# A change to a kernel

A Trainium2 kernel in Tile. Each change is traced through the code before it is run; then its result is given, and at the end why.

## The inputs

The reference program's inputs, by name, type and shape:

~~~text
x: float32 [4, 32, 128, 128]
L0_conv_key_w: float32 [1, 16, 16, 9, 2]
L0_conv_key_skip_w: float32 [1, 16]
L0_conv_key_skip_b: float32 [16]
L0_conv_query_w: float32 [1, 16, 16, 9, 2]
L0_conv_query_skip_w: float32 [1, 16]
L0_conv_query_skip_b: float32 [16]
L0_conv_value_w: float32 [1, 16, 16, 9, 2]
L0_conv_value_skip_w: float32 [1, 16]
L0_conv_value_skip_b: float32 [16]
L0_conv_proj_w: float32 [16, 1, 32, 17, 2]
L0_conv_proj_skip_w: float32 [16, 1]
L0_conv_proj_skip_b: float32 [1]
L0_conv_norm1_g: float32 [1]
L0_conv_norm1_b: float32 [1]
L0_conv_attn_norm_g: float32 [1]
L0_conv_attn_norm_b: float32 [1]
L0_conv_norm2_g: float32 [1]
L0_conv_norm2_b: float32 [1]
L0_conv_mixer_w1: float32 [1, 1, 32, 17, 2]
L0_conv_mixer_skip_w1: float32 [1, 1]
L0_conv_mixer_skip_b1: float32 [1]
L0_conv_mixer_norm_g1: float32 [1]
L0_conv_mixer_norm_b1: float32 [1]
L0_conv_mixer_w2: float32 [1, 1, 32, 17, 2]
L0_conv_mixer_skip_w2: float32 [1, 1]
L0_conv_mixer_skip_b2: float32 [1]
L0_conv_mixer_norm_g2: float32 [1]
L0_conv_mixer_norm_b2: float32 [1]
L0_conv_mixer_out_g: float32 [1]
L0_conv_mixer_out_b: float32 [1]
L0_ffn_W: float32 [128, 128]
L0_ffn_V: float32 [128, 128]
L0_ffn_gamma: float32 [128]
L0_ffn_beta: float32 [128]
L1_conv_bias: float32 [1, 32, 1, 1]
L1_conv_up_filter: float32 [1, 1, 12, 12]
L1_conv_dn_filter: float32 [1, 1, 12, 12]
L1_ffn_W: float32 [128, 128]
L1_ffn_V: float32 [128, 128]
L1_ffn_gamma: float32 [128]
L1_ffn_beta: float32 [128]
~~~

## The kernel

This version passes the check below. Parts that the changes do not touch are left out, as marked.

~~~python
from contextlib import ExitStack, contextmanager
import numpy as np
import concourse.bass as bass
import concourse.tile as tile
from concourse import mybir
from concourse._compat import with_exitstack
from concourse.masks import make_identity
F32 = mybir.dt.float32
AF = mybir.ActivationFunctionType
ALU = mybir.AluOpType
AX = mybir.AxisListType
PSUM = bass.MemoryType.PSUM
P = 128
NB, NT = 4, 32
NH = 16
KH, KW = 32, 17
# ... lines 17 to 153 left out
HEAD_VECTORS = [
    "query_skip_w", "key_skip_w", "value_skip_w", "proj_skip_w",
    "query_skip_b", "key_skip_b", "value_skip_b",
]
SCALARS = [
    "proj_skip_b", "norm1_g", "norm1_b", "attn_norm_g", "attn_norm_b", "norm2_g", "norm2_b",
# ... lines 160 to 163 left out
N_SC = len(HEAD_VECTORS) * NH + len(SCALARS) + NT
C_E = 0
C_DW = C_E + 130
C_CR = C_DW + 96
C_SW = C_CR + 128
# ... lines 169 to 172 left out
C_DCM = C_SIG + 1
C_ID = C_DCM + 1
C_BO = C_ID + 32
C_TW = C_BO + 128
C_TP = C_TW + KW
C_HP = C_TP + 1
C_DB = C_HP + 1
C_N = C_DB + NB
# ... lines 181 to 183 left out
W_N = 5248
def _constants():
    c = np.zeros((P, C_N), np.float64)
    h = np.arange(128)
    kh = np.arange(-16, 16)
    kw = np.arange(KW)
    eh = np.exp(-2j * np.pi * np.outer(h, kh) / 128) / 128
    ew = np.exp(-2j * np.pi * np.outer(h, kw) / 128) / 128
    h2 = np.arange(64)
    k64 = np.arange(-32, 32)
    k33 = np.arange(33)
    c33 = np.where((k33 == 0) | (k33 == 32), 1.0, 2.0)
    rows = np.exp(2j * np.pi * k64 * (h2[:, None, None] / 64 - h[None, :, None] / 128)).sum(-1) / 128
# ... lines 197 to 204 stand in the diff
    c[:, C_CR : C_CR + 64] = cols.real
    c[:, C_CR + 64 : C_CR + 128] = -cols.imag
    twice = np.where(kw == 0, 1.0, 2.0)[:, None]
    sw = twice * np.exp(2j * np.pi * np.outer(kw, h) / 128)
    sh = np.exp(2j * np.pi * np.outer(kh, h) / 128)
    c[0:32, C_EH2 : C_EH2 + 128] = sh.real
    c[32:64, C_EH2 : C_EH2 + 128] = -sh.imag
    c[64:128, C_EH2 : C_EH2 + 128] = c[0:64, C_EH2 : C_EH2 + 128]
    c[:, C_SIG] = 1.0
    c[:, C_TW : C_TW + KW] = twice[:, 0]
    c[:, C_HP] = 1.0
    c[0::32, C_HP] = 0.5
    for b in range(NB):
        o = 32 * b
        c[o : o + KW, C_SW : C_SW + 128] = sw.real
        c[o : o + KW, C_SW + 128 : C_SW + 256] = sw.imag
# ... lines 221 to 224 left out
        c[o : o + 32, C_DB + b] = 1.0
        c[o, C_DCM] = 1.0
        c[o : o + 32, C_ID : C_ID + 32] = np.eye(32)
        c[o : o + 32, C_BO + o : C_BO + o + 32] = 1.0
        c[o : o + KW, C_TP] = twice[:, 0]
    return np.ascontiguousarray(c.astype(np.float32))
# ... lines 231 to 243 left out
):
    nc = tc.nc
    mm = nc.tensor.matmul
    tt = nc.vector.tensor_tensor
    stt = nc.vector.scalar_tensor_tensor
    ts = nc.vector.tensor_scalar
    keep = ctx.enter_context(tc.tile_pool(name="keep", bufs=1))
    l0 = ctx.enter_context(ExitStack())
    first = l0.enter_context(tc.tile_pool(name="first", bufs=1))
    small = l0.enter_context(tc.tile_pool(name="small0", bufs=3))
    XA = keep.tile([P, NB, NT, P], F32, name="XA")
    WXY = keep.tile([P, 4 * P * TP * NB + 2048], F32, name="WXY")
    WX = WXY[:, : 4 * P * TP * NB].rearrange("p (o h n) -> p o h n", o=4, h=P)
    cst = first.tile([P, C_N], F32, name="cst")
    sc = keep.tile([P, N_SC], F32, name="sc")
    fw = keep.tile([P, 2, 258], F32, name="fw")
    ident = keep.tile([P, P], F32, name="ident")
    make_identity(nc, ident)
    mean_mat = keep.tile([P, P], F32, name="mean_mat")
    nc.vector.memset(mean_mat, 1.0 / P)
# ... lines 264 to 271 left out
    def head(name):
        o = HEAD_VECTORS.index(name) * NH
        return sc[:, o : o + NH]
    def scalar(name):
        o = len(HEAD_VECTORS) * NH + SCALARS.index(name)
        return sc[:, o : o + 1]
    def token_bias(t):
        o = len(HEAD_VECTORS) * NH + len(SCALARS) + t
        return sc[:, o : o + 1]
    def per_head(v):
        return v.unsqueeze(2).broadcast_to([P, NH, NT])
    def per_token(v):
        return v.unsqueeze(1).broadcast_to([P, NH, NT])
    def halves(n, k):
        e = [n * i // k for i in range(k + 1)]
        return [slice(a, b) for a, b in zip(e, e[1:])]
    dcm = cst[:, C_DCM : C_DCM + 1]
# ... lines 289 to 294 left out
    def rsqrt_of(pool, o, v, eps, n):
        e, q, d = (pool.tile([P, NT], F32, tag=f"rq_{k}", name=f"rq_{k}")[:, :n] for k in "eqd")
        nc.vector.tensor_scalar_add(e, v, eps)
        nc.scalar.activation(q, e, AF.Sqrt)
        nc.vector.reciprocal(o, q)
        stt(d, o, -0.5, o, ALU.mult, ALU.mult)
        tt(d, d, e, ALU.mult)
        stt(o, d, 1.5, o, ALU.add, ALU.mult)
# ... lines 303 to 322 left out
    class Inputs:
# ... lines 324 to 333 left out
        def prepare(self):
# ... lines 335 to 337 left out
        def normalised(self, t, r, n, vector=True):
            xn = self.wk.tile([P, NB, P], F32, tag="xn", name="xn")
            for b in range(NB):
                if vector and b % 2 == 0:
                    ts(xn[:, b, :], XA[:, b, t, :], r(b), n(b), ALU.mult, ALU.add)
                else:
                    nc.scalar.activation(xn[:, b, :], XA[:, b, t, :], AF.Identity, bias=n(b), scale=r(b))
            return xn
        def turn(self, xn):
            p = self.ps_t.tile([P, NB, P], F32, tag=self.tags[0], name="ps_xt")
            for b in range(NB):
                nc.tensor.transpose(p[:, b, :], xn[:, b, :], ident)
            return p
        def transposed(self, xn):
            return self.turned(self.turn(xn))
        def turned(self, p):
            xt = self.wk.tile([P, NB, P], F32, tag="xt", name="xt")
            nc.scalar.copy(xt, p)
            return xt
        def multiply(self, t, xt):
            self.held[t] = self.ps_w.tile([P, NB, P], F32, tag=self.tags[1], name="ps_wx")
            mm(self.held[t], self.t[:, 0, :], xt, start=True, stop=True)
        def product_stats(self, t):
            nc.vector.bn_stats(self.stats[:, t, :], self.held[t].rearrange("p b w -> p (b w)"))
        def product_copy(self, t):
            j = t % TP * NB
            nc.scalar.copy(WX[:, t // TP, :, j : j + NB], self.held[t].rearrange("p b w -> p w b"))
# ... lines 365 to 368 left out
    def forward_cols(a1, n, ps):
        p = ps.tile([P, 512], F32, tag="big", name="ps_pf")[:, : 2 * n].rearrange("p (r n) -> p r n", r=2)
        dr, di, ndi = (cst[:, C_DW + 32 * i : C_DW + 32 * i + 32] for i in range(3))
        for out_, w, part, first_ in ((0, dr, 0, True), (0, ndi, 1, False), (1, di, 0, True), (1, dr, 1, False)):
            for b in range(NB):
                mm(p[32 * b : 32 * b + 32, out_, :], w, a1(part, b), start=first_, stop=not first_)
        return p
    def inverse_columns(g, ps, sb):
        p1 = [ps.tile([P, 4, P], F32, tag=f"inv1{k}", name="ps_inv1") for k in range(2)]
        for i in range(4):
            for k in range(2):
                for b in (0, 2, 1, 3):
                    q = slice(32 * b, 32 * b + 32)
                    mm(p1[b // 2][64 * (b % 2) : 64 * (b % 2) + 64, i, :], g(q, i, 1 - k),
                       cst[q, C_SW + 128 * k : C_SW + 128 * k + 128], start=(k == 0), stop=(k == 1))
            if i % 2 == 1:
                yield None
        Q = [sb.tile([P, 4, P], F32, tag=f"invq{k}", name="invq") for k in range(2)]
        for k in range(2):
            nc.scalar.copy(Q[k], p1[k])
            yield Q
    def inverse_rows(Q, b0, ps):
        out_ = []
        for b in (b0, b0 + 1):
            q = slice(64 * (b % 2), 64 * (b % 2) + 64)
            p2 = ps.tile([P, 512], F32, tag="big", name="ps_inv2").rearrange("p (i w) -> p i w", w=P)
            mm(p2, cst[q, C_EH2 : C_EH2 + 128], Q[b0 // 2][q], start=True, stop=True)
# ... lines 396 to 398 left out
    def in_order(*more):
        traced = nc.cur_bb.bb.instructions
        n, last = len(traced), {}
        yield
        E = mybir.EngineType
        for i in traced[n:]:
            if i.engine in (E.PE, E.DVE, E.Activation, E.Pool, *more):
                if i.engine in last:
                    tc.add_manual_dep(
                        i, last[i.engine].name,
                        mybir.DependencyInfo(mybir.DependencyClass.NoSync, mybir.DependencyReason.DATA),
                        reason="in_order")
                last[i.engine] = i
# ... lines 412 to 420 left out
    ones_sq = mw.tile([P, P], F32, name="ones_sq")
    nc.vector.memset(ones_sq, 1.0)
    att = l0.enter_context(ExitStack())
    aw = att.enter_context(tc.tile_pool(name="attw", bufs=1))
    KQ, WQ = 16, 9
    MQ = KQ * WQ
    HB = 16
    Drep = WXY[:, 0:4352].rearrange("p (g k r j w) -> p g k r j w", k=8, r=2, j=4, w=KW)
    Mrep = WXY[:, 4352:5504].rearrange("p (g k r m) -> p g k r m", k=8, r=2, m=MQ // 8)
    m1T = WXY[:, 5504:6592].rearrange("p (a b c) -> p a b c", b=KH, c=KW)
    Frep = WXY[:, 6592:10944].rearrange("p (b k r j w) -> p b k r j w", b=NB, k=8, r=2, j=4)
    CTbd = WXY[:, 10944:11072]
    PTs = WXY[:, 11072:12096].rearrange("p (a b c) -> p a b c", b=4, c=P)
# ... lines 434 to 444 stand in the diff
    tm = WXY[:, 16384 : 16384 + 8 * MQ].rearrange("p (g r m) -> p g r m", g=4, r=2)
    early = ExitStack()
    psa = early.enter_context(tc.tile_pool(name="psa", bufs=2, space=PSUM))
    psb = early.enter_context(tc.tile_pool(name="psb", bufs=3, space=PSUM))
# ... lines 449 to 455 stand in the diff
    Wv = WXY[:H, : 6 * KH * NH].rearrange("p (w r k) -> p w r k", w=3, r=2)
    skips = wp.tile([P, 4], F32, name="skips")
    def load(b, t0):
        nc.sync.dma_start(XA[:, b, t0 : t0 + TC, :], x[b, t0 : t0 + TC].rearrange("t h w -> h t w"))
    load(0, 0)
    load(0, TC)
    nc.scalar.dma_start(W.rearrange("p w r k -> p (w r k)"), spec[:, W_QA:W_VA])
    nc.sync.dma_start(cst[:, :C_SW], consts[:, :C_SW])
    for v in range(4):
        nc.gpsimd.dma_start(skips[:, v : v + 1], scal[v * NH : v * NH + NH].unsqueeze(0).broadcast_to([8, NH]))
    load(0, 2 * TC)
    load(0, 3 * TC)
    taps_in = []
# ... lines 469 to 475 left out
    nc.sync.dma_start(cst[:, C_SW:], consts[:, C_SW:])
# ... lines 477 to 479 left out
    nc.gpsimd.memset(CTbd, 0.0)
    nc.gpsimd.tensor_copy(rep4, cst[:, C_ID : C_ID + 32].unsqueeze(1).broadcast_to([P, 4, 32]))
    dram = early.enter_context(tc.tile_pool(name="replicas", bufs=1, space=bass.MemoryType.DRAM))
    def weights():
        mw_, mp_ = skips[:, 2:3], skips[:, 3:4]
        def hermitian(wr, wi, d, dm):
            tt(d, wr[:, 31:0:-1], wr[:, 1:], ALU.subtract)
# ... lines 487 to 491 left out
        def turned_weights(w, n, name):
            p = big(name).rearrange("p (a w) -> p a w", w=H)
            for r in range(2):
                for j in range(n):
                    nc.tensor.transpose(p[:, n * r + j], w[:, r, P * j : P * j + P], ident[0:H, 0:H])
            return p[:, : 2 * n]
        def mirrors(p, w, n):
            for r in range(2):
                for j in range(n):
                    nc.tensor.transpose(p[:, n * r + j : n * r + j + 1], w[0:1, r, P * j : P * j + P], ident[0:1, 0:1])
        def real_weights(w, m, n):
            tt(w[:, :n, 0], w[:, :n, 0], m[:, :n], ALU.add)
            tt(w[:, n:, 0], w[:, n:, 0], m[:, n:], ALU.subtract)
            ts(w[:, :, 0], w[:, :, 0], 0.5, None, ALU.mult)
            return w[:, :n], w[:, n:]
        def everywhere(t, dst, name):
            n = t.shape[1]
            d = dram.tile([NH, 8, n], F32, name=name)
            nc.sync.dma_start(d.rearrange("h k n -> k h n"), t)
            for h in range(4):
                nc.sync.dma_start(dst[32 * h : 32 * h + 32],
                                  d[h::4].rearrange("g k n -> g (k n)").unsqueeze(0).broadcast_to([32, 4, 8 * n]))
        QK = wp.tile([P, 2, 4, WQ], F32, name="QK")
        m = wp.tile([P, 2, 4], F32, name="mQK")
        pm_ = big("ps_mir")
        for i in range(2):
            p = turned_weights(W[:, 2 * i], 2, "ps_qk")
            mirrors(pm_[:, 4 * i : 4 * i + 4], W[:, 2 * i + 1], 2)
            nc.scalar.copy(QK[:, i], p[:, :, :WQ])
        nc.scalar.copy(m, pm_[:, :8].rearrange("p (i a) -> p i a", i=2))
# ... lines 522 to 525 left out
        stt(t1, qr, sq, kr, ALU.add, ALU.mult)
        tt(t2, qi, ki, ALU.mult)
        tt(t1, t1, t2, ALU.add)
        stt(Mx[:, 0:2], qr, sk, t1, ALU.mult, ALU.add)
        stt(t1, qr, sq, ki, ALU.add, ALU.mult)
        stt(t2, kr, sk, qi, ALU.add, ALU.mult)
        tt(Mx[:, 2:4], t1, t2, ALU.subtract)
# ... lines 533 to 542 left out
        yield True
        hermitian(Wv[:, 2, 0].rearrange("p (k h) -> p k h", h=NH), Wv[:, 2, 1].rearrange("p (k h) -> p k h", h=NH),
# ... lines 545 to 555 left out
        (vr, vi), (pr, pi) = real_weights(VP[:, 0], mv, 4), (VP[:, 1, :4], VP[:, 1, 4:])
# ... lines 557 to 584 left out
    def filters():
# ... lines 586 to 591 left out
        for k in range(2):
# ... lines 593 to 600 left out
            nc.vector.tensor_reduce(rsum, F, AX.X, ALU.add)
            rows = small_([n, n, 2], "frows")
            tt(rows, ident[0:n, 0:n].unsqueeze(2).broadcast_to([n, n, 2]),
               rsum.unsqueeze(1).broadcast_to([n, n, 2]), ALU.mult)
            yield True
            p = big("ps_f")
            mm(p[:n, 0:24], ones_sq[0:n, 0:n], fsq[:, 0:2, :].rearrange("p a b -> p (a b)"), start=True, stop=True)
            mm(p[:n, 24 : 24 + 2 * n], ones_sq[0:n, 0:n], rows.rearrange("p a b -> p (a b)"), start=True, stop=True)
            sums = small_([n, 24 + 2 * n], "sums")
            nc.vector.tensor_copy(sums, p[:n, : 24 + 2 * n])
            yield True
            total = small_([n, 2], "total")
            nc.vector.tensor_reduce(total, sums[:, :24].rearrange("p (a b) -> p a b", a=2), AX.X, ALU.add)
            bound = small_([n, 1], "bound")
            tt(bound, total[:, 0:1], total[:, 0:1], ALU.mult)
            stt(bound, bound, FILTER_TOL * FILTER_TOL, total[:, 1:2], ALU.mult, ALU.mult)
            d = small_([n, 2, 12], "fd")
            tt(d, rsum.unsqueeze(2).broadcast_to([n, 2, 12]), sums[:, :12].unsqueeze(1).broadcast_to([n, 2, 12]),
               ALU.mult)
            stt(d, F, total[:, 0:1], d, ALU.mult, ALU.subtract)
            tt(d, d, d, ALU.mult)
            ts(d, d, bound, None, ALU.is_le)
            nc.vector.tensor_reduce(ok[:n, 2 + k : 3 + k], d.rearrange("p r b -> p (r b)"), AX.X, ALU.add)
            yield True
# ... lines 625 to 627 left out
            nc.vector.reciprocal(total[:, 0:1], total[:, 0:1])
# ... lines 629 to 642 left out
            yield True
        nc.gpsimd.dma_start(hankel[:, P - 1 - PAD : P + PAD], taps)
        yield True
    with (
        tc.tile_pool(name="a1", bufs=2) as a1p,
        tc.tile_pool(name="sco", bufs=1) as sp,
    ):
        rv4 = WXY[:, 17536:18048].rearrange("p (b q t) -> p b q t", b=NB, q=4)
        factors = {}
        def stats(k, n):
            b, t0 = k // 2, HB * (k % 2)
            m = n * HB
            st = a1p.tile([P, NT, 6], F32, name="st")[:, :m]
            for i in range(m):
                nc.vector.bn_stats(st[:, i, :], XA[:, b, t0 + i, :])
                if i % 4 == 3:
                    yield True
            mean, var, r, nmr = (sm([P, NT], f"p1_{k}")[:, :m] for k in "mvrn")
            row_stats(st, m, mean, var)
            rsqrt_of(a1p, r, var, 1e-6, m)
            stt(nmr, mean, -1.0, r, ALU.mult, ALU.mult)
            tt(var, var, r, ALU.mult)
            tt(rv4[:, b, :, t0 : t0 + m], var.unsqueeze(1).broadcast_to([P, 4, m]),
               r.unsqueeze(1).broadcast_to([P, 4, m]), ALU.mult)
            for j in range(n):
                q = slice(HB * j, HB * j + HB)
                factors[k + j] = r[:, q], nmr[:, q]
            yield True
        def normalise(k, images):
            b, t0 = k // 2, HB * (k % 2)
            r, nmr = factors[k]
            for i in images:
                u = XA[:, b, t0 + i, :]
                if i % 8 not in (1, 4, 6):
                    nc.scalar.activation(u, u, AF.Identity, bias=nmr[:, i : i + 1], scale=r[:, i : i + 1])
                else:
                    ts(u, u, r[:, i : i + 1], nmr[:, i : i + 1], ALU.mult, ALU.add)
        def transform(k):
            b, t0 = k // 2, HB * (k % 2)
            if t0 == 0:
                pfs[b] = ps1.tile([P, NT, 16], F32, tag="pf", name="ps_pf")
            A1 = a1p.tile([P, HB, 130], F32, name="A1")
            normalise(k, range(0, 3))
            for n, j in enumerate(range(0, HB, 3)):
                m = min(3, HB - j)
                normalise(k, range(j + 3, min(j + 6, HB)))
# ... lines 689 to 698 stand in the diff
                for g in range(4):
                    half, r = divmod(g, 2)
                    w = (di if r else dr) if part == 0 else (dr if r else ndi)
# ... lines 702 to 713 stand in the diff
            nc.sync.dma_start(normed[n0 : n0 + HB].rearrange("n h w -> h n w"), XA[:, b, t0 : t0 + HB, :])
            yield True
        def scores(b):
            FF = sp.tile([P, 2, 16, NT], F32, tag="KM", name="FF")
            Fe, F4 = FF[:, 0], FF[:, 1]
            nc.scalar.copy(Fe.rearrange("p k t -> p t k"), pfs.pop(b))
            nc.vector.transpose(F4.rearrange("p k w -> p (k w)"), Fe.rearrange("p k t -> p (k t)"))
            yield True
            for g in range(4):
                half, r = divmod(g, 2)
                q = slice(32 * g, 32 * g + 32)
                p = big("ps_fr")[:, : 16 * KW].rearrange("p (k w) -> p k w", w=KW)
                mm(p, rep4[q].rearrange("p h s -> p (h s)"), F4[q, :, :KW], start=True, stop=True)
                nc.scalar.copy(Frep[:, b, :, r, 2 * half : 2 * half + 2].rearrange("p k j w -> p j k w"),
                               p.rearrange("p (j k) w -> p j k w", k=8))
                if g % 2 == 1:
                    yield True
            FK = sp.tile([P, 2, MQ], F32, tag="FK", name="FK")
# ... lines 732 to 734 left out
            KM = sp.tile([P, 4, 2, MQ], F32, tag="KM", name="KM")
            def times(o, x_, r):
                tt(o.rearrange("p g (k m) -> p g k m", k=8), Mrep[:, :, :, x_],
                   FK[:, r].rearrange("p (k m) -> p k m", k=8).unsqueeze(1).broadcast_to([P, 4, 8, MQ // 8]), ALU.mult)
            times(KM[:, :, 0], 0, 0)
            times(KM[:, :, 1], 0, 1)
            yield True
            p = big("ps_fq")
            for k in range(3):
                nc.tensor.transpose(p[:96, 32 * k : 32 * k + 32], fk[0:32, 96 * k : 96 * k + 96], ident[0:32, 0:32])
            FQ = sp.tile([96, 3, 32], F32, tag="FQ", name="FQ")
            nc.scalar.copy(FQ, p[:96, :96].rearrange("p (k t) -> p k t", k=3))
            times(tm[:, :, 0], 1, 1)
            times(tm[:, :, 1], 1, 0)
            yield True
            tt(KM[:, :, 0], KM[:, :, 0], tm[:, :, 0], ALU.subtract)
            tt(KM[:, :, 1], KM[:, :, 1], tm[:, :, 1], ALU.add)
            yield True
            KT = sp.tile([96, 3, 4, P], F32, tag="KT", name="KT")
            keys[0] = KT
            for k in range(3):
                p = big("ps_kt").rearrange("p (g n) -> p g n", g=4)
                for g in range(4):
                    nc.tensor.transpose(p[:96, g], KM[:, g].rearrange("p r m -> p (r m)")[:, 96 * k : 96 * k + 96], ident)
# ... lines 759 to 774 stand in the diff
        for k in range(2):
            for _ in stats(k, 1):
# ... lines 777 to 862 stand in the diff
    psm = mixing.enter_context(tc.tile_pool(name="psm", bufs=4, space=PSUM))
    squares = late.tile([P, NT], F32, name="squares")
    junk = late.tile([P, 512], F32, name="junk")
    pms = {}
    def mix(k):
        pms[k] = psm.tile([P, 512], F32, tag="pm", name="pm")
        mm(pms[k], CTbd, XR[:, 4 * k : 4 * k + 4, :].rearrange("p h w -> p (h w)"), start=True, stop=True)
    def mix_copy(k):
        nc.scalar.copy(XR[:, 4 * k : 4 * k + 4, :].rearrange("p h w -> p (h w)"), pms[k])
        if (4 * k + 4) % ROWS == 0:
            h = slice(4 * k + 4 - ROWS, 4 * k + 4)
            nc.sync.dma_start(mixed[:, h, :], XR[:, h, :])
    def mix_square(k):
        nc.scalar.activation(junk, pms.pop(k), AF.Square, accum_out=squares[:, k : k + 1])
    FmT = late.tile([P, 2 * KH, KW], F32, name="FmT")
    def mixed_coefficients():
        for q in halves(8, 3):
            n = q.stop - q.start
            p = psm.tile([P, 512], F32, tag="pm", name="ps_cf")[:, : 8 * n * KW].rearrange("p (a w) -> p a w", w=KW)
            for b in range(NB):
                c = slice(32 * b, 32 * b + 32)
                mm(p[c], CTbd[c, c], Frep[c, b, q].rearrange("p k r j w -> p (k r j) w"), start=True, stop=True)
            for r in range(2):
                nc.scalar.copy(FmT.rearrange("p (r j k) w -> p r k j w", r=2, k=8)[:, r, q],
# ... lines 887 to 893 left out
    def norms(np_, psn):
# ... lines 895 to 908 left out
        def weighted(o, total, t):
            nc.vector.tensor_reduce(o, t, AX.X, ALU.add)
            stt(o, total, 2.0, o, ALU.mult, ALU.subtract)
# ... lines 912 to 923 left out
        def FU():
            tt(FuT, Fm, Ym, ALU.add)
            stt(FuT[:, :, 0, 0], YT[:, :, 0, 0], -0.5, FuT[:, :, 0, 0], ALU.mult, ALU.add)
# ... lines 927 to 929 left out
        def D(k):
            tt(GT[:, k], GT[:, k], V2[:, k], (ALU.subtract, ALU.add)[k])
# ... lines 932 to 959 left out
        def WV():
            if redo is not None:
                inputs.prepare()
        def GI():
            ts(gI, ident, scalar("attn_norm_g"), None, ALU.mult)
        def EQ():
            nc.vector.tensor_reduce(total, squares, AX.X, ALU.add)
        def CH():
            stt(var, total, 1.0 / P**2, var, ALU.mult, ALU.add)
            ts(vs[:, 1:2], var, g2e, 1e-10, ALU.mult, ALU.add)
            stt(vs[:, 2:3], vs[:, 1:2], 1e-5, v0, ALU.mult, ALU.add)
# ... lines 971 to 973 left out
        def E1():
            stt(e1, rs[:, 2:3], vs[:, 1:2], rs[:, 1:2], ALU.mult, ALU.mult)
            ts(factors[:, 4:36], cst[:, C_ID : C_ID + 32], e1, scalar("mixer_norm_g1"), ALU.mult, ALU.mult)
        def BC():
            mm(e2[:, 64:96], cst[:, C_BO : C_BO + 128], factors[:, 4:36], start=True, stop=True)
        def H0():
            first_mixer(slice(0, TM), e2[:, 64:96])
            nc.vector.tensor_copy(factors[:, 4:36], e2[:, 64:96])
            stt(factors[:, 0:1], rs[:, 1:2], scalar("norm2_g"), scalar("attn_norm_g"), ALU.mult, ALU.mult)
            nc.vector.tensor_copy(factors[:, 1:2], rs[:, 0:1])
            tt(factors[:, 2:3], vs[:, 0:1], rs[:, 0:1], ALU.mult)
        def N0():
            nc.scalar.mul(H1[:, 0, :, 0:TM], H1[:, 2, :, 0:TM], -1.0)
        work = {"K": K, "KG": KG, "KN": KN, "FU": FU, "P": P_, "D": D, "GS": GS, "G0": G0, "W0": W0,
                "HM": HM, "TG": TG, "VA": VA, "VB": VB, "VS": VS, "VC": VC, "W1": W1, "TY": TY, "WT": WT,
                "WV": WV, "GI": GI, "M": mix, "C": mix_copy, "S": mix_square, "EQ": EQ, "XB": images_back, "CH": CH, "PW": PW,
# ... lines 990 to 999 left out
    def first_mixer(t, e):
        n = t.stop - t.start
        h, y = (v[:, 1:3, :, t].rearrange("p r k t -> p (r k) t") for v in (H1, Y3))
        tt(h, h, e[:, t].unsqueeze(1).broadcast_to([P, 2 * KH, n]), ALU.mult)
        stt(h, y, scalar("mixer_skip_w1"), h, ALU.mult, ALU.add)
    YT = late.tile([P, 2, KH, 32], F32, name="YT")
    nc.gpsimd.memset(YT[:, :, :, KW:], 0.0)
    with (
        tc.tile_pool(name="df", bufs=8) as dfp,
        tc.tile_pool(name="psy", bufs=1, space=PSUM) as psy,
    ):
        ys = [psy.tile([P, 8, 2 * KW], F32, name=f"ps_y{k}") for k in range(4)]
        df, steps = {}, [(g, x_) for g in range(4) for x_ in range(2)]
        def weighted(n, b):
            g, x_ = steps[n]
            t = dfp.tile([P, 2, KH * KW], F32, name="df")
            tt(
                t.rearrange("p r (k m) -> p r k m", k=8),
                Drep[:, g, :, x_].rearrange("p k j w -> p k (j w)").unsqueeze(1).broadcast_to([P, 2, 8, 4 * KW]),
                Frep[:, b].rearrange("p k r j w -> p r k (j w)"), ALU.mult)
            df[n, b] = t.rearrange("p r (k m) -> p r k m", k=8)
        def summed(n, k):
            g, x_ = steps[n]
            r, half = divmod(k, 2)
# ... lines 1024 to 1030 stand in the diff
                if piece == "CF":
                    mixed_coefficients()
                    continue
                name = piece.rstrip("0123456789.")
                {"F": weighted, "Y": summed, "M": mix, "C": mix_copy, "S": mix_square}[name](
                    *map(int, piece[len(name) :].split(".")))
        for k in range(4):
            r, half = divmod(k, 2)
            dst = YT[:, r, 16 * half : 16 * half + 16, :KW].rearrange("p (j k) w -> p k j w", k=8)
            src_ = ys[k].rearrange("p k (j w) -> p k j w", j=2)
            if k % 2 == 0:
                nc.vector.tensor_copy(dst, src_)
            else:
                nc.scalar.copy(dst, src_)
        nc.vector.memset(YT[:, 0, 16, 0:1], 0.0)
    with (
        tc.tile_pool(name="nrm", bufs=1) as np_,
        tc.tile_pool(name="psn", bufs=1, space=PSUM) as psn,
# ... lines 1049 to 1051 left out
    with (
        tc.tile_pool(name="m1", bufs=1) as m1,
        tc.tile_pool(name="m2", bufs=2) as m2,
        tc.tile_pool(name="ps4", bufs=4, space=PSUM) as ps4,
        tc.tile_pool(name="ps4s", bufs=1, space=PSUM) as ps4s,
        tc.tile_pool(name="psf", bufs=1, space=PSUM) as psf,
    ):
# ... lines 1059 to 1073 left out
        st1, A, pf, zst, zd, sq, parts, sums_, sa = ({} for _ in range(9))
        vec, FH, Q, p2, fst, rs, norm, xn, ps_x, xt = ({} for _ in range(10))
        pool, pools = nc.gpsimd.tensor_tensor, nc.gpsimd.tensor_scalar
        last = chunks - 1
# ... lines 1078 to 1081 left out
        def first_halves(g, t0):
            return inverse_columns(lambda q, i, k: g(q, t0 + i, slice(k, k + 2)), ps4s, m2)
# ... lines 1084 to 1086 left out
        def of_tokens(c):
            return slice(c * TM, (c + 1) * TM)
        spread = WXY[:, 64 : 64 + 2 * P + NT]
        def AD(c, k):
            for n in range(2):
                ts(spread[:, n * P : n * P + P], ident, factors[:, n : n + 1], None, ALU.mult)
            ts(spread[:, 2 * P :], cst[:, C_ID : C_ID + 32], factors[:, 2:3], None, ALU.mult)
        def AP(c, k):
            sums_["ab"] = p = psf.tile([P, 512], F32, tag="t", name="ps_ab")[:, : 2 * P + NT]
            mm(p[:, : 2 * P], ones_sq, spread[:, : 2 * P], start=True, stop=True)
            mm(p[:, 2 * P :], cst[:, C_BO : C_BO + 128], spread[:, 2 * P :], start=True, stop=True)
        def AC(c, k):
            p = sums_.pop("ab")
            nc.scalar.copy(aB, p[:, :P])
            nc.scalar.copy(r1B, p[:, P : 2 * P])
            nc.scalar.copy(q1L, p[:, 2 * P :])
        def HR(c, k):
            first_mixer(slice(TM, NT), factors[:, 4:36])
        def HN(c, k):
            nc.gpsimd.tensor_scalar(H1[:, 0, :, TM:], H1[:, 2, :, TM:], -1.0, None, ALU.mult)
        def FHI(c, k):
            if k == "a":
                FH[c] = first_halves(lambda q, t, k: H1[q, k, :, t].rearrange("p r k -> p (r k)"), c * TM)
            next(FH[c])
        def QI(c, k):
            Q[c] = next(FH[c])
# ... lines 1113 to 1126 left out
            p = ps4.tile([P, 512], F32, tag="big", name="ps_st1").rearrange("p (t k) -> p t k", k=64)
# ... lines 1128 to 1155 left out
        def M1(c, k):
            s_ = sq.pop(c)
            tt(s_[:, 0], s_[:, 0], s_[:, 1], ALU.add)
            pq = m1.tile([P, 2, TM, KH], F32, tag="pq", name="pq")
# ... lines 1160 to 1288 left out
        def XN(c, k):
            if c < last:
                j, half = int(k[0]), k[1]
                images = [(b, j, j * NB + b, b) for b in ((0, 1) if half == "a" else (2, 3))]
                *_, r, o = norm[c, ""]
            else:
                b0, i0, half = int(k[0]), int(k[1]), k[2]
# ... lines 1296 to 1330 left out
            nc.scalar.activation(m1.tile([P, 1], F32, name="one"), bsum, AF.Sigmoid, scale=0.0)
# ... lines 1332 to 1347 left out
    def sequential():
        nonlocal small
        small = ctx.enter_context(tc.tile_pool(name="small1", bufs=3))
        xtp = ctx.enter_context(tc.tile_pool(name="xtp", bufs=1))
# ... lines 1352 to 1438 left out
        with tc.tile_pool(name="stage", bufs=1) as stage:
# ... lines 1440 to 1489 left out
    def parallel():
        nonlocal small
        small = ctx.enter_context(tc.tile_pool(name="small1", bufs=3))
        xtp = ctx.enter_context(tc.tile_pool(name="xtp", bufs=1))
# ... lines 1494 to 1499 left out
        class Recurrence(Inputs):
# ... lines 1501 to 1505 left out
            def scan(self, after=None):
# ... lines 1507 to 1513 left out
                G = rest[:, 1024 : 1024 + QS * P].rearrange("p (q n) -> p q n", q=QS)
                nc.gpsimd.memset(G[:, 0, 0:NB], 0.0)
                last = xtp.tile([P, NT * NB], F32, name="last")
                ys = {}
                with tc.tile_pool(name="ps_s", bufs=1, space=PSUM) as ps_s:
# ... lines 1519 to 1554 left out
            def check(self):
                last, G, prev = self.ends
# ... lines 1557 to 1574 left out
        with tc.tile_pool(name="ps_f", bufs=1, space=PSUM) as ps_f:
# ... lines 1576 to 1579 left out
        with (
            tc.tile_pool(name="cv", bufs=2) as cv,
            tc.tile_pool(name="cv3", bufs=3) as cv3,
            tc.tile_pool(name="ps_r", bufs=1, space=PSUM) as ps_r,
            tc.tile_pool(name="ps_d", bufs=1, space=PSUM) as ps_d,
            tc.tile_pool(name="ps_e", bufs=1, space=PSUM) as ps_e,
            tc.tile_pool(name="ps_k", bufs=2, space=PSUM) as ps_k,
            in_order(mybir.EngineType.SP),
        ):
# ... lines 1589 to 1615 left out
            def scales(tag, groups):
                def piece(q):
                    m, e, r, o = held[tag, q]
                    nc.gpsimd.tensor_tensor(r, e, neg_half[:, : groups[q] * NB], ALU.pow)
                return piece
# ... lines 1621 to 1646 left out
            def in_rounds(name, pool, products):
                def piece(n):
                    def run(u):
                        if n == 0:
                            banks[name, u] = pool(u).tile([P, 2, 4 * P], F32, tag="x", name=f"ps_{name}")
                        last = {}
                        for i, j, dst, data, taps in products(u, banks[name, u], n):
                            m = mm(dst, data, taps, start=(n == 0 and (i, j) not in last), stop=(n == 1),
                                   skip_group_check=True)
# ... lines 1656 to 1804 left out
        rows = XA.rearrange("p b t w -> p (b t) w")
# ... lines 1806 to 1812 left out
        with (
            tc.tile_pool(name="outp", bufs=3) as outp,
            tc.tile_pool(name="ps_t", bufs=2, space=PSUM) as ps_t,
            tc.tile_pool(name="ps_l", bufs=1, space=PSUM) as ps_l,
# ... lines 1817 to 1850 left out
        with tc.tile_pool(name="ps_c", bufs=1, space=PSUM) as ps_c:
# ... lines 1852 to 1947 left out
~~~

## The check

Each version is built for the chip and then run in the instruction-level simulator with its race detector on. The run must end, and the outputs must be finite and agree with the reference within bounds. A version can fail by a data race, a semaphore race, a deadlock, NaN or inf, wrong values, a read of memory that it has not written, or a refusal by the build. The simulator fills memory that was never written with NaN and refuses most reads of bytes that still belong to an earlier tile. Tile gives a tile its slot at its first write; tiles of one tag take their slots in the order in which the code first writes them, while other ready work may be reordered; a deadlock over slots is found when the kernel is built.

## Change 1, to the kernel above

~~~diff
--- before.py
+++ after.py
@@ -197,8 +197,11 @@
     cols = (c33 * np.exp(2j * np.pi * k33 * (h2[None, :, None] / 64 - h[:, None, None] / 128))).sum(-1) / 128
     c[:, C_E : C_E + 32] = eh.real
     c[:, C_E + 32 : C_E + 64] = eh.imag
-    c[:, C_E + 64 : C_E + 128] = rows.real.T
-    c[:, C_E + 128 : C_E + 130] = rows.imag.T[:, :2]
+    turn = 2 * np.pi * np.outer(h2, np.arange(1, 32)) / 64
+    basis = np.concatenate([(h2[:, None] % 2 == np.arange(2)) / np.sqrt(32), np.cos(turn) / np.sqrt(32),
+                            np.sin(turn) / np.sqrt(32)], 1)
+    c[:, C_E + 64 : C_E + 128] = rows.real.T @ basis
+    c[:, C_E + 128 : C_E + 130] = (rows.imag.T @ basis)[:, :2]
     c[:, C_DW : C_DW + KW] = ew.real
     c[:, C_DW + 32 : C_DW + 32 + KW] = ew.imag
     c[:, C_DW + 64 : C_DW + 64 + KW] = -ew.imag
@@ -434,11 +437,7 @@
     scratch = att.enter_context(tc.tile_pool(name="scratch", bufs=1, space=bass.MemoryType.DRAM))
     normed, mixed = (scratch.tile([P, P, P], F32, name=k) for k in ("normed", "mixed"))
     XR = XA.rearrange("p b t w -> p (b t) w")
-    gram = aw.tile([P, NT], F32, name="gram")
     s4 = aw.tile([P, NB], F32, name="s4")
-    sT = aw.tile([P, 1], F32, name="sT")
-    sL = aw.tile([P, NT], F32, name="sL")
-    sTL = aw.tile([P, NT], F32, name="sTL")
     ndcm = aw.tile([P, 1], F32, name="ndcm")
     rep4 = WXY[:, 12096:12224].rearrange("p (a b) -> p a b", b=32)
     Rn = WXY[:, 12288 : 12288 + 32 * P].rearrange("p (h n) -> p h n", n=P)
@@ -449,7 +448,7 @@
     ps1 = early.enter_context(tc.tile_pool(name="ps1", bufs=1, space=PSUM))
     def big(name):
         return psb.tile([P, 512], F32, tag="big", name=name)
-    psc = ps1.tile([P, NH, NT], F32, name="psc")
+    psc = ps1.tile([P, NB, 4, NT], F32, name="psc")
     wp = early.enter_context(tc.tile_pool(name="wprep", bufs=1))
     H = 32
     W = WXY[:H, 0 : 8 * 16 * NH].rearrange("p (w r k) -> p w r k", w=4, r=2)
@@ -689,10 +688,7 @@
                 p = psa.tile([P, 3, 130], F32, tag="st1", name="ps_st1")
                 for i in range(m):
                     mm(p[:, i, :], XA[:, b, t0 + j + i, :], cst[:, C_E : C_E + 130], start=True, stop=True)
-                if n % 3 == 0:
-                    nc.vector.tensor_copy(A1[:, j : j + m, :], p[:, :m])
-                else:
-                    nc.scalar.copy(A1[:, j : j + m, :], p[:, :m])
+                nc.scalar.copy(A1[:, j : j + m, :], p[:, :m])
                 yield True
             dr, di, ndi = (cst[:, C_DW + 32 * i : C_DW + 32 * i + 32] for i in range(3))
             for part in range(2):
@@ -702,12 +698,11 @@
                     mm(pfs[b][32 * g : 32 * g + 32, t0 : t0 + HB, :], w,
                        A1[:, :, 32 * part + 16 * half : 32 * part + 16 * half + 16], start=(part == 0), stop=(part == 1))
             p = big("ps_pr").rearrange("p (j k) -> p j k", k=32)
-            for part in range(2):
-                for half in range(2):
-                    q = slice(64 * half, 64 * half + 64)
-                    a = (A1[:, :, 64 + 32 * half : 96 + 32 * half] if part == 0 else
-                         A1[:, :, 128:130].unsqueeze(2).broadcast_to([P, HB, 16, 2]))
-                    mm(p[q], cst[:, C_CR + 64 * part : C_CR + 64 * part + 64], a, start=(part == 0), stop=(part == 1))
+            for half in range(2):
+                mm(p[64 * half : 64 * half + 64], cst[:, C_CR : C_CR + 64], A1[:, :, 64 + 32 * half : 96 + 32 * half],
+                   start=True, stop=True)
+            mm(p[0:64, :, 0:2], cst[:, C_CR + 64 : C_CR + 128], A1[:, :, 128:130], start=False, stop=True,
+               skip_group_check=True)
             dst = Rn[:, :, b * NT + t0 : b * NT + t0 + HB].rearrange("p h j -> p j h")
             nc.scalar.copy(dst, p)
             n0 = b * NT + t0
@@ -759,16 +754,87 @@
                 nc.scalar.copy(KT[:, k], p[:96])
                 yield True
             for k in range(3):
-                mm(psc[32 * b : 32 * b + 32].rearrange("p h s -> p (h s)"), FQ[:, k, :],
-                   KT[:, k].rearrange("p g n -> p (g n)"), start=(k == 0), stop=(k == 2))
-            yield True
-        pg = ps1.tile([P, 64], F32, tag="pg", name="pg")
-        def grams(k):
-            q = slice(64 * k, 64 * k + 64)
-            for h in range(32):
-                mm(pg[q], Rn[:, h, q], Rn[:, h, q], start=(h == 0), stop=(h == 31))
-                if h % 8 == 7:
-                    yield True
+                for g in range(4):
+                    mm(psc[32 * g : 32 * g + 32, b].rearrange("p q s -> p (q s)"), FQ[:, k, :], KT[:, k, g],
+                       start=(k == 0), stop=(k == 2))
+            yield True
+        pg = ps1.tile([P, 9, NT], F32, tag="pg", name="pg")
+        def gram(b):
+            q = slice(32 * b, 32 * b + 32)
+            for i in range(8):
+                for g in range(4):
+                    mm(pg[32 * g : 32 * g + 32, b], Rn[:, 8 * g + i, q], Rn[:, 8 * g + i, q],
+                       start=(i == 0), stop=(i == 7))
+            part = sp.tile([P, NT], F32, tag="part", name="part")
+            nc.scalar.copy(part, pg[:, b])
+            yield True
+            mm(pg[:, 4 + b], rep4.rearrange("p a t -> p (a t)"), part, start=True, stop=True)
+            yield True
+        wqk, heads, sTL, pv_ = (sp.tile(n_, F32, name=k_) for n_, k_ in (
+            ([P, 4], "wqk"), ([P, 4, NT], "heads"), ([P, NB, NT], "sTL"), ([P, NH], "pv_")))
+        def scales():
+            p = big("ps_s4")[:, :NB]
+            for b in range(NB):
+                mm(p[:, b : b + 1], rv4[:, b].rearrange("p q t -> p (q t)"), mean_mat[:, 0:1], start=True, stop=True)
+            nc.vector.tensor_copy(s4, p)
+            rsqrt_of(a1p, s4, s4, 1e-5, NB)
+            ts(s4, s4, scalar("norm1_g"), None, ALU.mult)
+            yield True
+            sd = sp.tile([P, NB, NT], F32, name="sd")
+            each = s4.unsqueeze(2).broadcast_to([P, NB, NT])
+            tt(sd, cst[:, C_ID : C_ID + 32].unsqueeze(1).broadcast_to([P, NB, NT]), each, ALU.mult)
+            p = big("ps_sl")[:, : NB * NT].rearrange("p (b t) -> p b t", b=NB)
+            mm(p.rearrange("p b t -> p (b t)"), cst[:, C_BO : C_BO + 128], sd.rearrange("p b t -> p (b t)"),
+               start=True, stop=True)
+            tt(sTL, p, each, ALU.mult)
+            yield True
+            for g in range(4):
+                h, q = slice(4 * g, 4 * g + 4), slice(32 * g, 32 * g + 32)
+                stt(wqk[q], head("query_skip_w")[q, h], 1.0 / 64, head("key_skip_w")[q, h], ALU.mult, ALU.mult)
+            yield True
+            tt(pv_, head("proj_skip_w"), head("value_skip_w"), ALU.mult)
+            pq = sp.tile([P, 4, 4], F32, name="pq")
+            tt(pq, pv_.rearrange("p (g q) -> p g q", g=4),
+               cst[:, C_DB : C_DB + 4].unsqueeze(1).broadcast_to([P, 4, 4]), ALU.mult)
+            pg_ = sp.tile([P, 4], F32, name="pg_")
+            nc.vector.tensor_reduce(pg_, pq, AX.X, ALU.add)
+            yield True
+            tt(heads, cst[:, C_ID : C_ID + 32].unsqueeze(1).broadcast_to([P, 4, NT]),
+               pg_.unsqueeze(2).broadcast_to([P, 4, NT]), ALU.mult)
+            nc.scalar.activation(sp.tile([P, 1], F32, name="one"), pg_[:, 0:1], AF.Exp, scale=0.0)
+            yield True
+        def attend(b):
+            def by_head(v):
+                return v.unsqueeze(2).broadcast_to([P, 4, NT])
+            def by_token(v):
+                return v.unsqueeze(1).broadcast_to([P, 4, NT])
+            Pm = sp.tile([P, 4, NT], F32, tag="Pm", name="Pm")
+            mx = sp.tile([P, 4], F32, tag="mx", name="mx")
+            tt(Pm, by_head(wqk), by_token(pg[:, 4 + b]), ALU.mult)
+            tt(Pm, Pm, psc[:, b], ALU.add)
+            tt(Pm, Pm, by_token(sTL[:, b]), ALU.mult)
+            nc.vector.tensor_reduce(mx, Pm, AX.X, ALU.max)
+            tt(Pm, Pm, by_head(mx), ALU.subtract)
+            yield True
+            nc.scalar.activation(Pm, Pm, AF.Exp)
+            nc.vector.tensor_reduce(mx, Pm, AX.X, ALU.add)
+            nc.vector.reciprocal(mx, mx)
+            tt(Pm, Pm, by_head(mx), ALU.mult)
+            yield True
+            p = big("ps_pt")[:, :P]
+            nc.tensor.transpose(p, Pm.rearrange("p q s -> p (q s)"), ident)
+            ts(PTs[:, 0, b], p, s4[:, b : b + 1], None, ALU.mult)
+            nc.scalar.mul(PTs[:, 1, b], PTs[:, 0, b], -1.0)
+            yield True
+            q = slice(32 * b, 32 * b + 32)
+            for g in range(4):
+                mm(pg[q, 8], heads[:, g], PTs[:, 0, b, 32 * g : 32 * g + 32], start=(g == 0), stop=(g == 3))
+            tt(CTbd[q, q], pg[q, 8], cst[q, C_ID : C_ID + 32], ALU.add)
+            yield True
+        def attention(b):
+            yield from scores(b)
+            yield from gram(b)
+            yield from attend(b)
         pfs, keys = {}, {}
         prepare = weights()
         extra = filters() if redo is not None else None
@@ -777,86 +843,29 @@
                 pass
             if k == 0:
                 next(prepare)
-        before = ahead = None
-        halfway = grams(0)
+        before = ahead = scaling = None
         for k in range(2 * NB):
             if k % 2 == 0:
                 for _ in ahead or ():
                     pass
                 ahead = stats(k + 2, 2) if k + 2 < 2 * NB else None
+                scaling = scales() if k == 4 else scaling
             for _ in transform(k):
-                for other in (ahead, prepare if k > 2 else None, before, halfway if k == 5 else None, extra if k > 4 else None):
+                for other in (ahead, prepare if k > 2 else None, before, scaling, before if k > 3 else None):
                     if other is not None:
                         next(other, None)
             if k % 2 == 1:
-                for _ in before or ():
-                    pass
-                before = scores(k // 2)
-                next(before)
+                last = attention(k // 2)
+                next(last)
+                for other in (before, scaling if k > 4 else None):
+                    for _ in other or ():
+                        pass
+                before = last
         for h in range(0, P, ROWS):
             nc.sync.dma_start(XR[:, h : h + ROWS, :], normed[:, h : h + ROWS, :])
-        p = big("ps_s4")[:, :NB]
-        for b in range(NB):
-            mm(p[:, b : b + 1], rv4[:, b].rearrange("p q t -> p (q t)"), mean_mat[:, 0:1], start=True, stop=True)
-        nc.vector.tensor_copy(s4, p)
-        rsqrt_of(a1p, s4, s4, 1e-5, NB)
-        ts(s4, s4, scalar("norm1_g"), None, ALU.mult)
-        for _ in range(5):
-            next(before)
-        for _ in grams(1):
-            pass
-        for _ in before:
-            pass
-        nc.scalar.activation(a1p.tile([96, 1], F32, name="one"), keys[0][:, 2, 3, P - 1 : P], AF.Exp, scale=0.0)
-        for _ in prepare:
-            pass
-        for _ in extra or ():
-            pass
-        d4 = sp.tile([P, NB], F32, name="d4")
-        tt(d4, s4, cst[:, C_DB : C_DB + NB], ALU.mult)
-        nc.vector.tensor_reduce(sT, d4, AX.X, ALU.add)
-        sd = sp.tile([P, NT], F32, name="sd")
-        ts(sd, cst[:, C_ID : C_ID + 32], sT, None, ALU.mult)
-        for b in range(NB):
-            q = slice(32 * b, 32 * b + 32)
-            nc.scalar.copy(gram[q, :], pg[q, 32 * (b % 2) : 32 * (b % 2) + 32])
-        p = big("ps_sl")[:, :NT]
-        mm(p, cst[:, C_BO : C_BO + 128], sd, start=True, stop=True)
-        nc.vector.tensor_copy(sL, p)
-        ts(sTL, sL, sT, None, ALU.mult)
-        wqk = sp.tile([P, NH], F32, name="wqk")
-        tt(wqk, head("query_skip_w"), head("key_skip_w"), ALU.mult)
-        ts(wqk, wqk, 1.0 / 64, None, ALU.mult)
-        Pm = sp.tile([P, NH, NT], F32, tag="KM", name="Pm")
-        tt(Pm, per_head(wqk), per_token(gram), ALU.mult)
-        tt(Pm, Pm, psc, ALU.add)
-        tt(Pm, Pm, per_token(sTL), ALU.mult)
-        mx = sp.tile([P, NH], F32, name="mx")
-        nc.vector.tensor_reduce(mx, Pm, AX.X, ALU.max)
-        tt(Pm, Pm, per_head(mx), ALU.subtract)
-        nc.scalar.activation(Pm, Pm, AF.Exp)
-        nc.vector.tensor_reduce(mx, Pm, AX.X, ALU.add)
-        nc.vector.reciprocal(mx, mx)
-        tt(Pm, Pm, per_head(mx), ALU.mult)
-        p = big("ps_pt").rearrange("p (g n) -> p g n", g=4)
-        for g in range(4):
-            nc.tensor.transpose(p[:, g], Pm[:, 4 * g : 4 * g + 4, :].rearrange("p h s -> p (h s)"), ident)
-        tt(PTs[:, 0].rearrange("p g (b t) -> p g b t", b=NB), p.rearrange("p g (b t) -> p g b t", b=NB),
-           s4.unsqueeze(1).unsqueeze(3).broadcast_to([P, 4, NB, NT]), ALU.mult)
-        nc.scalar.mul(PTs[:, 1], PTs[:, 0], -1.0)
-        pv_ = sp.tile([P, NH], F32, name="pv_")
-        tt(pv_, head("proj_skip_w"), head("value_skip_w"), ALU.mult)
-        Pv = sp.tile([P, NH, NT], F32, tag="KT", name="Pv")
-        tt(Pv, Pm, per_head(pv_), ALU.mult)
-        C = sp.tile([P, NT], F32, name="C")
-        nc.vector.tensor_reduce(C, Pv.rearrange("p h s -> p s h"), AX.X, ALU.add)
-        CT = sp.tile([P, NT], F32, name="CT")
-        tt(C, C, sL, ALU.mult)
-        tt(C, C, cst[:, C_ID : C_ID + 32], ALU.add)
-        nc.vector.transpose(CT, C)
-        for b in range(NB):
-            q = slice(32 * b, 32 * b + 32)
-            nc.vector.tensor_copy(CTbd[q, 32 * b : 32 * b + 32], CT[q])
+        for other in (before, prepare, extra):
+            for _ in other or ():
+                pass
     early.close()
     mixing = att.enter_context(ExitStack())
     late = mixing.enter_context(tc.tile_pool(name="late", bufs=1))
@@ -1024,7 +1033,7 @@
             m = slice(2 * KW * half, 2 * KW * (half + 1))
             for b in range(NB):
                 c = slice(32 * b, 32 * b + 32)
-                mm(ys[k][c], PTs[:, 1 if (x_ == 1 and r == 0) else 0, g, c],
+                mm(ys[k][c], PTs[:, 1 if (x_ == 1 and r == 0) else 0, b, 32 * g : 32 * g + 32],
                    df[n, b][:, r ^ x_, :, m], start=(n == 0), stop=(n == len(steps) - 1))
         with in_order():
             for piece in SUMS.split():
~~~

### Trace

1. Hunks in order.
   - `_constants`: the 64 row columns at `C_E + 64` and the two at `C_E + 128` are multiplied by `basis`.
   - `gram`, `sT`, `sL`, `sTL` leave pool `aw`.
   - `psc` becomes `[P, NB, 4, NT]`.
   - `transform`: the A1 evacuation is all on Scalar, and the imaginary product becomes one 32-column matmul with `start=False`.
   - `scores`: `psc` is now written per quadrant g and image b.
   - `pg` becomes `[P, 9, NT]`. New generators are `gram(b)`, `scales()`, `attend(b)` and `attention(b)`, with `sp` tiles `part`, `wqk`, `heads`, `sTL`, `pv_`, `sd`, `pq`, `pg_`, `one`, `Pm`, `mx`.
   - The driving loop is rewritten and the tail block is removed.
   - `summed` indexes `PTs` as `[b, 32g:32g+32]`.

2. Is the basis complete and orthonormal? Columns: 2 parity indicators, 31 cosines and 31 sines, so 64. Each indicator has 32 ones divided by sqrt(32), norm 1. The cosine squares sum to 32, divided by 32, norm 1. In `rows`, k and -k cancel in the imaginary part, leaving k=-32, which as a function of h2 is (-1)^h2. That lies in the span of the two parity columns, so keeping `[:, :2]` loses nothing. The Gram product sums over all 64 rows, so a rotation leaves it unchanged.

3. Does `start=False` add to the right values? The half 0 matmul writes `p[0:64]` with start, setting the bits of all 512 columns on quadrants 0 and 1. Half 1 touches quadrants 2 and 3 only. The third writes `p[0:64, :, 0:2]`, 16*2 = 32 columns, matching the moving `A1[:, :, 128:130]`. The bits are set, so it adds. The Trainium skill's PSUM page gives clearing per bank and quadrant, which agrees. Basis indices 0 and 1 are in half 0. This closes.

4. Banks. `psc` is 4*4*32 = 512 fp32, one bank. `pg` is 9*32 = 288 fp32, one bank. With `pf` that is 3, plus `psa` 2 and `psb` 3: 8 banks, as many as exist.

5. Do groups in one bank spoil each other? In `psc`, for k=0 the four g start in four different quadrants, and k=1, 2 add. Another b uses other columns, after the earlier group has ended; a start clears bits, not data. `gram(b)` has the same form over i=0..7. The `pg[:, 4 + b]` matmul is a complete group, and `pg[q, 8]` runs g=0..3 without a yield. No open group is crossed in traced order.

6. Are `gram` and the `PTs` layout right? `rep4[p, a, t]` is 1 for p%32 == t, so `pg[:, 4 + b]` sums the four partial Grams and repeats the result in each quadrant. The transposed `Pm` has partitions (q, s) and columns (g, t). `summed` reads columns 32g..32g+31 for image b, which gives source (q, s) by token t. The scale `s4[:, b]` is per (q, t) row, hence per source token. The values are consistent.

7. Who writes `wqk`, `sTL`, `heads` and `s4` before `attend(0)` reads them? The only printed writers are in `scales()`, among them `nc.vector.tensor_copy(s4, p)`, `tt(sTL, p, each, ALU.mult)`, `stt(wqk[q], ...)` and `tt(heads, ...)`. The generator is created by `scaling = scales() if k == 4 else scaling`. Its body runs only on `next`, so not before `transform(4)`.

8. Run the loop.
   - k=0: `ahead = stats(2, 2)`, `before` None, `scaling` None.
   - k=1: after the transform, `last = attention(0)`, one `next` (Fe, F4). Nothing is drained; `before = attention(0)`.
   - k=2: `ahead = stats(4, 2)`; `scaling` stays None. `before` steps once per yield of the transform; the second `before` is off since `k > 3` is false.
   - k=3: it steps again. Then `last = attention(1)`, `next(last)`, and `for other in (before, scaling if k > 4 else None): for _ in other or (): pass`. Here `before` is still `attention(0)`, so it is run to its end.
   - k=4: `scaling` is made here for the first time.

9. Can the drain at k=3 stop short of `attend`? `attention` is `yield from scores(b)`, `yield from gram(b)`, `yield from attend(b)`. Draining exhausts all three. Thus by the end of k=3, `tt(Pm, by_head(wqk), by_token(pg[:, 4 + b]), ALU.mult)` has been emitted with b=0, and after it reads of `sTL[:, 0]`, `s4[:, 0:1]` and `heads`. No printed line has written any of these by then. `wqk` and `sTL` are fresh `sp` tiles, made just above by `sp.tile(...)`, so no left-out earlier line can fill them. A later write is ordered behind the read as write-after-read and cannot supply it.

10. Is there a second fault of the same sort? During `transform(4)` the first yield steps `ahead` = `stats(6, 2)` through bn_stats i=0..3, and then `scaling`, whose first piece reads `rv4[:, b]` for b=0..3. `rv4[:, 3]` is written by `stats(6, 2)` only after eight yields (m=32, one per four images). So floats 17920..18047 of `WXY` are read early too; `tm` ends at 16384 + 1152 = 17536 and does not cover them. A left-out memset could hide the NaN there but would not give the values.

11. Operands. `tt(sTL, p, each)` has one PSUM input, `tt(Pm, Pm, psc[:, b])` one, and `tt(CTbd[q, q], pg[q, 8], cst[...])` one. `part` is SBUF for the PE. None breaks an engine's access rule, so no earlier refusal comes from there.

12. Weighing. The arithmetic, layouts and banks hold. The order of emission does not: `attend(0)` reads `wqk` and `sTL` before `scales()` exists, on every schedule, since the reads precede the writes in the traced code. The `rv4[:, 3]` read comes later. The forecast is a read of memory never written. A refusal at build for a tile without a slot is a lesser possibility.

Verdict before the run: it reads memory that it has not written, or goes out of bounds (chance of passing: 4 in 100).

### Result

The version read memory that it had not written, or went out of bounds.

~~~text
RuntimeError: Attempt to read data for sbuf tensor wqk_161 (id: 32) accessed memory that's uninitialized
~~~

## Trying a fix

Steps 7 to 9 found this fault: the message's `wqk_161` is the `wqk` that `attend(0)` reads at the k=3 drain, before `scales()` exists. Step 10's early read of `rv4[:, 3]` is the same slip. Attends must follow a `scales()` that itself follows `stats(6, 2)`.

~~~diff
--- before.py
+++ after.py
@@ -835,5 +835,6 @@
             yield from scores(b)
             yield from gram(b)
-            yield from attend(b)
+            for i in (0, 1, 2) if b == 2 else (b,) if b > 2 else ():
+                yield from attend(i)
         pfs, keys = {}, {}
         prepare = weights()
@@ -852,5 +853,5 @@
                 scaling = scales() if k == 4 else scaling
             for _ in transform(k):
-                for other in (ahead, prepare if k > 2 else None, before, scaling, before if k > 3 else None):
+                for other in (ahead, prepare if k > 2 else None, before, before if k > 3 else None):
                     if other is not None:
                         next(other, None)
~~~

`stats(6, 2)` needs nine steps; `transform(4)` and `transform(5)` give seven each, so `rv4[:, 3]` exists when k=5 drains `scales()`. `attention(2)` has by then taken only its first step in `scores(2)`, so attends 0, 1 and 2 follow every scale, and `attend(3)` comes last. Tiles and PSUM columns stay as counted. The remaining risk is a hidden overlap in `WXY`, or a value or race fault that the first error hid. Chance of passing: 77 in 100.

The patched version passed the check.

The run confirms the new order of writes and reads in the simulator; the patched version was not run on a chip. The patch cures the fault but gives up stepping `scales()` inside the transforms. "at the k=3 drain" is false: on the printed yields (10 in `scores`, 2 in `gram`) that read comes at the 13th `next`, inside `transform(3)`. No run tested either hunk alone.

## Why change 1 failed

The deciding rule comes from the check: a version can fail by a read of memory that it has not written; and here, by Tile's traced order, a write traced after the read cannot supply it. Before the change, `s4`, `wqk` and `sTL` were written in the tail behind the loop, where every `stats` had been drained, and the softmax followed them there.

A chip would be harmed too. By the code the early `attend(0)` would take whatever bytes lie in `wqk`, `sTL`, `s4` and `heads`. This is not run on a chip.

The trace in hindsight. The forecast was right. Steps 7 to 9 decided it, and they hold. The second fault, in step 10, was not reached by the failing run; the patched version lacks it, since `scales()` first runs at the end of k=5, after `stats(6, 2)` is exhausted. The result settles step 12's doubt about a refusal at build: the simulator ran. The patched version's pass supports steps 2 to 6 and 11 in the simulator only. Step 10 left open a possible left-out memset and did not rest on it.

To carry over. When a serial tail is split into generators interleaved with a loop, find the first trip at which each consumer can run, drains included, and check that the generator writing its shared tiles has already been created and advanced past those writes.
